# A change to a kernel

A Trainium2 kernel in raw Bass. Each change is traced through the code before it is run; then its result is given, and at the end why.

## The inputs

From the reference program:

~~~python
kernel_name = 'mk_adaln_attn_ffn_d2_seqx_r4_b45e8d'
~~~

The reference program's inputs, by name, type and shape:

~~~text
x: float32 [4, 512, 256]
cond_64: float32 [4, 64]
fside_16xSxS_0: float32 [16, 512, 512]
mask_BxS_bf1: bool [4, 512]
mask_BxS_bk0: bool [4, 512]
L0_cond_g_norm: float32 [256]
L0_cond_Wq: float32 [256, 1024]
L0_cond_Wkv: float32 [256, 128]
L0_cond_q_scale: float32 [64]
L0_cond_k_scale: float32 [64]
L0_cond_null_attn_bias: float32 [16]
L0_cond_w0: float32 [1, 256]
L0_cond_b0: float32 [256]
L0_cond_g0: float32 [256]
L0_cond_w1: float32 [256, 256]
L0_cond_b1: float32 [256]
L0_cond_g1: float32 [256]
L0_cond_w2: float32 [256, 16]
L0_cond_b2: float32 [16]
L0_cond_Wout: float32 [1024, 256]
L0_cond_g_out: float32 [256]
L0_attn_wq: float32 [256, 256]
L0_attn_wk: float32 [256, 256]
L0_attn_wv: float32 [256, 256]
L0_attn_wo: float32 [256, 256]
L0_cond2_wt: float32 [8, 256]
L0_cond2_wg: float32 [8, 64]
L0_cond2_w_gate: float32 [8, 256, 128]
L0_cond2_w_up: float32 [8, 256, 128]
L0_cond2_w_down: float32 [8, 128, 256]
L0_cond2_sw_gate: float32 [256, 256]
L0_cond2_sw_up: float32 [256, 256]
L0_cond2_sw_down: float32 [256, 256]
L0_ffn_w1_w: float32 [1024, 256]
L0_ffn_w1_s: float32 [1024]
L0_ffn_w2_w: float32 [1024, 256]
L0_ffn_w2_s: float32 [1024]
L0_ffn_h1_w: float32 [1024, 1024]
L0_ffn_h1_s: float32 [1024]
L0_ffn_h2_w: float32 [1024, 1024]
L0_ffn_h2_s: float32 [1024]
L0_ffn_w3_w: float32 [256, 1024]
L0_ffn_w3_s: float32 [256]
L1_cond_g_in: float32 [256]
L1_cond_null_attn_bias: float32 [16]
L1_cond_Wq: float32 [256, 1024]
L1_cond_Wkv: float32 [256, 128]
L1_cond_Wo: float32 [1024, 256]
L1_cond_g_out: float32 [256]
L1_attn_wq: float32 [256, 256]
L1_attn_bq: float32 [256]
L1_attn_wk: float32 [256, 256]
L1_attn_bk: float32 [256]
L1_attn_wv: float32 [256, 256]
L1_attn_bv: float32 [256]
L1_attn_wo: float32 [256, 256]
L1_attn_bo: float32 [256]
L1_cond2_wt: float32 [8, 256]
L1_cond2_wg: float32 [8, 64]
L1_cond2_w_gate: float32 [8, 256, 128]
L1_cond2_w_up: float32 [8, 256, 128]
L1_cond2_w_down: float32 [8, 128, 256]
L1_cond2_sw_gate: float32 [256, 256]
L1_cond2_sw_up: float32 [256, 256]
L1_cond2_sw_down: float32 [256, 256]
L1_ffn_attention_mask: float32 [4, 1, 1024, 1024]
L1_ffn_position_ids: int32 [4, 1024]
L1_ffn_router_w: float32 [256, 1]
L1_ffn_router_b: float32 [1]
L1_ffn_wq: float32 [256, 256]
L1_ffn_wk: float32 [256, 256]
L1_ffn_wv: float32 [256, 256]
L1_ffn_wo: float32 [256, 256]
L1_ffn_w1: float32 [256, 1024]
L1_ffn_w2: float32 [1024, 256]
L1_ffn_ln1: float32 [256]
L1_ffn_ln2: float32 [256]
~~~

## The kernel

This version passes the check below. Parts that the changes do not touch are left out, as marked.

~~~python
from contextlib import ExitStack
import numpy as np
import concourse.bass as bass
from concourse import mybir
ALU = mybir.AluOpType
ACT = mybir.ActivationFunctionType
AX = mybir.AxisListType
F32 = mybir.dt.float32
BF16 = mybir.dt.bfloat16
U8 = mybir.dt.uint8
F32R = mybir.dt.float32r
I32 = mybir.dt.int32
U32 = mybir.dt.uint32
P = 128
B = 4
S = 512
# ... lines 17 to 19 left out
H = 16
# ... lines 21 to 37 left out
        self.engine, self.sem, self.n = engine, sem, 0
# ... lines 39 to 71 left out
        ins = dve.bn_stats(st[:, t, :], src(t))
    link(ins)
    for t in range(tiles):
        ins = dve.bn_aggr(mv[:, t, :], st[:, t, :])
# ... lines 76 to 83 left out
def cond_tiles(nc, ctx, layer):
    sb = lambda n, s, d=F32: ctx.enter_context(nc.sbuf_tensor(f"ca{layer}_" + n, s, d))
# ... lines 86 to 97 left out
    w.update({
# ... lines 99 to 101 left out
        "sc": sb("sc", [P, 4]), "qr": sb("qr", [P, 2, DH]),
# ... lines 103 to 105 left out
def load_cond(sp, a, w, tmp, sm):
# ... lines 107 to 110 left out
    for half in range(2):
        part = slice(half * DH, half * DH + DH)
# ... lines 113 to 123 left out
    link = Chain(dve, sm["cw_chain"])
# ... lines 125 to 133 left out
def spread_null_value(engine, w):
    for half in range(2):
        part = slice(half * DH, half * DH + DH)
# ... lines 137 to 143 left out
def key_sums(dve, w, prod, c):
    for s in range(SETS):
        ins = dve.tensor_reduce(w["wn"][:, c, :].rearrange("p (j c) -> p j c", j=4)[:, :, 2 * s:2 * s + 2],
                                prod[:, 512 * s:512 * s + 512].rearrange("p (j e d) -> p j e d", j=4, d=DH), AX.X, ALU.add)
    return ins
def table_tiles(pr, pt, Q1):
    spare = [pt[:, :, :, :].rearrange("p e t k -> p (e t k)"), pr[:, :, :, :].rearrange("p a e k -> p (a e k)"),
# ... lines 151 to 159 left out
    r.update(w1=take(1, DC, D), w2=take(1, DC, H), tab=take(1, NPOS)[0:H], b2=take(1, 1)[0:H])
    r.update(st=take(1, NP, 6), mv=take(1, NP, 2), ve=take(1, NP), rstd=take(1, NP))
    r.update(xst=take(1, B * NT, 6), xve=take(1, B * NT), square=take(1, DH))
    r.update(prod0=take(2, INNER), prod1=take(2, INNER), selectors=take(2, MC, P))
# ... lines 164 to 171 left out
def cond_attention(nc, env, w, layer, later=None, gated=None):
    L0 = layer == 0
    X, PS, ident, a, hTs = env["X"], env["PS"], env["ident"], env["dram"], env["hTs"]
    U = MC * NT
    N = B * U
    with ExitStack() as ctx:
        sb = lambda n, s, d=F32: ctx.enter_context(nc.sbuf_tensor(f"cb{layer}_" + n, s, d))
        sm = Sems(ctx, nc, COND_SEMS + (TABLE_SEMS if L0 else ""))
# ... lines 180 to 192 left out
        pr, pt = sb("pr", [P, 2, 2, S]), sb("pt", [P, 2, NT, S])
        if L0:
            sc = sb("sc", [P, 3, 2, S])
# ... lines 196 to 201 left out
            r = table_tiles(pr, pt, QT[1])
# ... lines 203 to 215 left out
        def biases(v, e):
            b, u, m, t = at(v)
            return sc[:, v % 3, e, 0:width(t)] if L0 else bias[:, m % 2, e, packed(t):packed(t) + width(t)]
        def tensor_program(pe):
# ... lines 220 to 286 left out
            def scores(v):
# ... lines 288 to 295 left out
                for e in range(2):
                    part = slice(DH * e, DH * e + DH)
# ... lines 298 to 300 left out
            def turn(v):
                b, u, m, t = at(v)
                for e in range(2):
# ... lines 304 to 306 left out
                    for j in range(t + 1):
                        ins = pe.transpose(PS[:, bank, j * P:j * P + P], pr[:, v % 2, e, j * P:j * P + P], ident)
                    ins.then_inc(ring.filled(("p", v, e)), 1)
            def values(b, m):
# ... lines 311 to 315 left out
                for j in range(NT):
                    for e in range(2):
                        part = slice(DH * e, DH * e + DH)
# ... lines 319 to 493 left out
        def vector_program(dve):
            link = Chain(dve, sm["ca_chain"])
            def normalise_x(b):
                for t in range(NT):
                    i = b * NT + t
                    ins = dve.tensor_scalar(xn[:, t, :], X[:, i, :], mv[:, i, 0:1], rstd[:, i:i + 1], ALU.subtract, ALU.mult)
# ... lines 500 to 507 left out
            def keys_values(b):
# ... lines 509 to 514 left out
                if L0:
                    link(dve.tensor_tensor(k2[:, :, :], k, k, ALU.mult))
                    dve.tensor_reduce(ks[:, :], k2[:, :, :], AX.X, ALU.add).then_inc(sm["ca_ks"], 1)
# ... lines 518 to 592 left out
            def null_difference(b):
                dve.wait_ge(sm["ca_D"], U * (b + 1))
                dve.tensor_tensor(pn[:, :, :], nm[:, b % 2], sneg[:, b % 2], ALU.subtract).then_inc(sm["ca_pd"], 1)
# ... lines 596 to 611 left out
            def out_normalised(b):
                dve.wait_ge(sm["ca_ostd"], b + 1)
                link(dve.reciprocal(orstd[:, :], ove[:, :]))
                for t in range(NT):
                    ins = dve.tensor_scalar(ob[:, t, :], ob[:, t, :], omv[:, t, 0:1], orstd[:, t:t + 1], ALU.subtract,
# ... lines 617 to 623 left out
            def last_normalised(t):
                dve.wait_ge(sm["ca_ostd"], B + t)
                link(dve.reciprocal(orstd[:, t:t + 1], ove[:, t:t + 1]))
                dve.tensor_scalar(ob[:, t, :], ob[:, t, :], omv[:, t, 0:1], orstd[:, t:t + 1], ALU.subtract,
# ... lines 628 to 632 left out
            def block_sums(b, c):
                ring.wait_emptied(dve, ("h", b, c))
                dve.tensor_reduce(gated["sums"][:, c, b, :], hTs[:, b * DC + c, :].rearrange("p (n k) -> p n k", k=64), AX.X, ALU.add)
            def last_row_statistics():
                for t in range(NT):
                    ins = dve.bn_stats(st[:, t, :], X[:, (B - 1) * NT + t, :])
# ... lines 639 to 648 left out
            def hidden_rows(layer):
# ... lines 650 to 652 left out
                for t in range(NP):
                    dve.scalar_tensor_tensor(out=r["h"][:, t, :], in0=r["h"][:, t, :], scalar=r["mv"][:, t, 0:1],
                                             in1=r["g1" if layer else "g0"], op0=ALU.subtract,
# ... lines 656 to 666 left out
            def row_statistics(lo, hi, loaded):
                dve.wait_ge(sm[loaded], 16)
                for i in range(lo, hi):
                    ins = dve.bn_stats(r["xst"][:, i, :], X[:, i, :])
# ... lines 671 to 675 left out
            def null_key_square():
# ... lines 677 to 680 left out
                dve.tensor_reduce(w["sc"][:, 1:2], r["square"], AX.X, ALU.add).then_inc(sm["cw_sum"], 1)
            def null_key():
                dve.wait_ge(sm["cw_root"], 1)
                link(dve.tensor_scalar(w["sc"][:, 2:3], w["sc"][:, 2:3], 1e-12, None, ALU.max))
                link(dve.reciprocal(w["sc"][:, 3:4], w["sc"][:, 2:3]))
                link(dve.tensor_scalar(w["kn"][:, :], w["kn"][:, :], w["sc"][:, 3:4], None, ALU.mult))
# ... lines 687 to 822 left out
            if later:
                dve.wait_ge(env["loads"]["kw_in"], 12 * 16)
                dve.tensor_tensor(later["bkp"][:, :, :], later["bk"][:, :].unsqueeze(2).to_broadcast([P, CH, 2]),
                                  later["parity"][:, :].unsqueeze(1).to_broadcast([P, CH, 2]), ALU.mult)
# ... lines 827 to 879 left out
        def scalar_program(act):
# ... lines 881 to 898 left out
            def exponential(v):
# ... lines 900 to 904 left out
                for e in range(2):
                    k = place(2 * m + e)
                    ins = act.activation(pr[:, v % 2, e, 0:n], biases(v, e), ACT.Exp,
# ... lines 908 to 918 left out
            def null_exponential(b):
                act.wait_ge(sm["ca_pd"], b + 1)
                act.activation(pn[:, :, :], pn[:, :, :], ACT.Exp).then_inc(sm["ca_pn"], 1)
# ... lines 922 to 950 left out
            if L0:
# ... lines 952 to 957 left out
                act.activation(w["sc"][:, 2:3], w["sc"][:, 1:2], ACT.Sqrt).then_inc(sm["cw_root"], 1)
# ... lines 959 to 1023 left out
        def sync_program(sp):
# ... lines 1025 to 1031 left out
            if L0:
# ... lines 1033 to 1037 left out
                load("xs_first", X[:, 0:NT, :], a["x"][0].rearrange("(t p) d -> p t d", p=P))
# ... lines 1039 to 1057 left out
                load("xs_in", X[:, NT:, :], a["x"][1:].rearrange("b (t p) d -> p (b t) d", p=P))
# ... lines 1059 to 1088 left out
HC = 4
# ... lines 1090 to 1093 left out
    sb = lambda n, s, d=F32: ctx.enter_context(nc.sbuf_tensor("ga_" + n, s, d))
# ... lines 1095 to 1130 left out
def gated_attention(nc, env, w):
    X, PS, ident, hTs = env["X"], env["PS"], env["ident"], env["hTs"]
    UNITS = 2 * NT
    LAST = UNITS * GROUPS
    with ExitStack() as ctx:
        sb = lambda n, s, d=F32: ctx.enter_context(nc.sbuf_tensor("gb_" + n, s, d))
        sm = Sems(ctx, nc, GATED_SEMS)
# ... lines 1138 to 1154 left out
        rows = lambda g: slice(32 * g, 32 * g + 32)
        first_bank = lambda x: 2 * (x % 2) if x < UNITS else 0
        last_bank = lambda i: 0 if i % 2 else 2
        chunk = lambda n: slice(n % HC * P, n % HC * P + P)
        heads = lambda n: slice(n % HC * HC, n % HC * HC + HC)
        spread = lambda x: x.rearrange("p t (g o d) -> p t g o d", g=HC, o=2)
        staged = {"wq": w["q8"], "wk": w["k8"]}
        def tensor_program(pe):
            def means(name):
                bank = ring.put(pe, name)
                for ch in range(DC):
                    for c in range(DC):
                        ins = pe.matmul(PS[:, bank, ch * B * NB:(ch + 1) * B * NB], w[name][:, c, ch * P:ch * P + P],
                                        hm[:, c, :, :].rearrange("p b n -> p (b n)"), start=(c == 0), stop=(c == DC - 1))
                ins.then_inc(ring.filled(name), 1)
            def block_scores(b):
                bank = ring.put(pe, ("bs", b))
                pe.wait_ge(sm["gt_kd"], b + 1)
                for ch in range(DC):
                    ins = pe.matmul(PS[0:NB, bank, ch * 2 * P:ch * 2 * P + 2 * P], qm[:, ch, b, :], kd[:, ch, :], start=True,
# ... lines 1175 to 1390 left out
        def vector_program(dve):
# ... lines 1392 to 1409 left out
            def gates(b):
# ... lines 1411 to 1418 left out
                dve.tensor_reduce(gdiag[:, :], gd[:, :, :], AX.X, ALU.add).then_inc(sm["gt_gd"], 1)
# ... lines 1420 to 1432 left out
            def block_maxima(n, i):
# ... lines 1434 to 1436 left out
                dve.tensor_reduce(bmax[:, n % 2, t, g:g + 2, 0:NB],
                                  PS[:, bank:bank + 2, :].rearrange("p g (n k) -> p g n k", k=64), AX.X, ALU.max)\
                   .then_inc(sm["gt_M"], 1)
            def maxima(n):
# ... lines 1441 to 1445 left out
                dve.tensor_reduce(negated, bmax[:, n % 2], AX.X, ALU.max, negate=True).then_inc(sm["gt_nm"], 1)
# ... lines 1447 to 1465 left out
            def chosen_blocks(n):
                bank = ring.take(dve, ("aT", n))
                most = PS[:, bank, P:P + 2]
                link(dve.tensor_reduce(most, PS[:, bank, 0:P].rearrange("p (e k) -> p e k", k=64), AX.X, ALU.max))
                dve.scalar_tensor_tensor(out=sel[:, :, :], in0=most.unsqueeze(1).to_broadcast([P, NT * HC, 2]),
# ... lines 1471 to 1491 left out
            def project_out(b, k):
                bank = ring.take(dve, ("wo", b, k))
                x = X[:, b * NT + 2 * k:b * NT + 2 * k + 2, :]
# ... lines 1495 to 1533 left out
        def scalar_program(act):
# ... lines 1535 to 1548 left out
            def gate_rows(n):
                bank = ring.take(act, ("gate", n))
                if n == 0:
                    for g in range(HC):
                        part = slice(32 * g, 32 * g + AD)
# ... lines 1554 to 1557 left out
            def project_values(b, k):
# ... lines 1559 to 1563 left out
                for o in range(2):
                    part = slice(64 * o, 64 * o + 64)
                    ins = act.activation(Vb[part, b % 2, 2 * k:2 * k + 2, :, o, :], src[part], ACT.Copy)
                ins.then_inc(ring.emptied(("v", b, k)), 1)
            def shifted(n):
                act.wait_ge(sm["gt_a"], n + 1)
                act.activation(aa[:, n % 3], aa[:, n % 3], ACT.Exp).then_inc(sm["gt_ae"], 1)
            def probabilities(n, i):
# ... lines 1572 to 1577 left out
                act.activation(pt[:, n % 2, g:g + 2, t, :], PS[:, bank:bank + 2, :], ACT.Exp)\
# ... lines 1579 to 1712 left out
NE = 8
# ... lines 1714 to 1720 left out
    sb = lambda n, s, d=F32: ctx.enter_context(nc.sbuf_tensor(f"ex{layer}_" + n, s, d))
# ... lines 1722 to 1732 left out
def load_experts(sp, a, w, sm, layer):
    pre = f"L{layer}_cond2_"
    for es, sem in ((slice(0, 2), "ex_first"), (slice(2, NE), "ex_more")):
# ... lines 1736 to 1748 left out
    sb = lambda n, s, d=F32: ctx.enter_context(nc.sbuf_tensor("ff_" + n, s, d))
# ... lines 1750 to 1774 left out
def expert_layer(nc, env, layer, wr, sel, later=None, out=None):
    L0 = layer == 0
    X, PS, ident, a = env["X"], env["PS"], env["ident"], env["dram"]
    with ExitStack() as ctx:
        sb = lambda n, s, d=F32: ctx.enter_context(nc.sbuf_tensor(f"eb{layer}_" + n, s, d))
        sm = Sems(ctx, nc, EXPERT_SEMS + (FFN_SEMS if L0 else CHOICE_SEMS))
# ... lines 1781 to 1783 left out
        lg, sc, pri, s1, s2, sc2 = (sb(n, [P, NT, NE]) for n in ("lg", "sc", "pri", "s1", "s2", "sc2"))
        mx, su, m1, m2, pm = (sb(n, [P, NT]) for n in ("mx", "su", "m1", "m2", "pm"))
# ... lines 1786 to 1825 left out
        with nc.Block() as block:
            def tensor_program(pe):
                def turn_x(b, c):
                    bank = mixed.put(pe, ("x", b, c))
                    for t in range(NT):
                        ins = pe.transpose(PS[:, bank, t * P:t * P + P], X[:, b * NT + t, c * P:c * P + P], ident)
# ... lines 1832 to 2075 left out
                def token_scores(ring, q, pair):
                    groups = (2 * pair, 2 * pair + 1)
                    banks = [ring.put(pe, ("S", q, gg)) for gg in groups]
                    if pair == 0:
                        at(("qkT", q)).wait_emptied(pe, ("qkT", q))
                    for ch in range(HC):
                        for gg, bank in zip(groups, banks):
                            part = slice(32 * gg, 32 * gg + 32)
                            ins = pe.matmul(PS[0:R, bank, ch * R:ch * R + R], qkT[part, 0, ch, :], qkT[part, 1, ch, :],
                                            start=True, stop=True, tile_position=(32 * gg, 0))
                            if ch == HC - 1:
# ... lines 2087 to 2134 left out
                def back_to_rows(ring, q):
                    for half in range(2):
                        bank = ring.put(pe, ("sc", q, half))
# ... lines 2138 to 2144 left out
                        ins.then_inc(ring.filled(("sc", q, half)), 1)
# ... lines 2146 to 2271 left out
            def vector_program(dve):
# ... lines 2273 to 2285 left out
                def route_start(b):
# ... lines 2287 to 2291 left out
                    link(dve.tensor_reduce(mx[:, :], lg[:, :, :], AX.X, ALU.max))
                    dve.tensor_tensor(lg[:, :, :], lg[:, :, :], wide(mx), ALU.subtract).then_inc(sm["ex_ready"], 1)
                def pick(scores, top, chosen):
                    link(dve.tensor_reduce(top[:, :], scores[:, :, :], AX.X, ALU.max))
                    link(dve.tensor_tensor(pri[:, :, :], scores[:, :, :], wide(top), ALU.is_equal))
                    link(dve.tensor_tensor(pri[:, :, :], pri[:, :, :], first, ALU.mult))
                    link(dve.tensor_reduce(pm[:, :], pri[:, :, :], AX.X, ALU.max))
                    link(dve.tensor_tensor(chosen[:, :, :], pri[:, :, :], wide(pm), ALU.is_equal))
                def route_first(b):
                    dve.wait_ge(sm["ex_exp"], b + 1)
                    link(dve.tensor_reduce(su[:, :], lg[:, :, :], AX.X, ALU.add))
                    link(dve.reciprocal(su[:, :], su[:, :]))
                    link(dve.tensor_tensor(sc[:, :, :], lg[:, :, :], wide(su), ALU.mult))
                    pick(sc, m1, s1)
                def route_second(b):
                    link(dve.tensor_scalar(sc2[:, :, :], s1[:, :, :], -1.0, 1.0, ALU.mult, ALU.add))
                    link(dve.tensor_tensor(sc2[:, :, :], sc2[:, :, :], sc[:, :, :], ALU.mult))
                    link(dve.tensor_tensor(sc2[:, :, :], sc2[:, :, :], s1[:, :, :], ALU.subtract))
                    pick(sc2, m2, s2)
                def route_end(b):
# ... lines 2312 to 2315 left out
                    link(dve.tensor_tensor(s1[:, :, :], s1[:, :, :], sc[:, :, :], ALU.mult))
                    dve.tensor_tensor(comb[:, :, 0:NE], s1[:, :, :], wide(m1), ALU.mult)
                    dve.tensor_tensor(comb[:, :, 32:CR], s1[:, :, :], wide(m1), ALU.mult).then_inc(sm["ex_comb"], 1)
                def copy_weights(b):
# ... lines 2320 to 2322 left out
                    dve.tensor_tensor(cT[32:CR, :], PS[32:CR, bank, :], cT[32:CR, :].bitcast(F32),
                                      ALU.subtract).then_inc(mixed.emptied(("cT", b)), 1)
# ... lines 2325 to 2348 left out
                def halves(step, j):
                    part = slice(2 * j, 2 * j + 2)
                    return [[right(step, i, n)[:, part, :] for n in range(2)] for i in range(2)], part
                def first_sums(b, step, j):
# ... lines 2353 to 2359 left out
                    dve.tensor_tensor(T1(b)[:, part, :], B_[0][1], B_[0][0], ALU.subtract).then_inc(sm["st_T1"], 1)
                    dve.wait_ge(sm["st_T1"], 2 * (2 * b + step - 1) + j + 1)
                    dve.tensor_tensor(T2[:, part, :], B_[1][1], T1(b)[:, part, :], ALU.subtract).then_inc(sm["st_T2"], 1)
                def third_sum(b, step, j):
                    B_, part = halves(step, j)
                    dve.tensor_tensor(B_[0][1], B_[1][1], B_[0][1], ALU.subtract).then_inc(sm["st_T3"], 1)
                def fourth_sum(b, step, j):
# ... lines 2367 to 2371 left out
                    dve.tensor_tensor(T4[:, part, :], B_[1][0], T2[:, part, :], ALU.subtract).then_inc(sm["st_T4"], 1)
# ... lines 2373 to 2437 left out
                def add_out(b, i):
# ... lines 2439 to 2448 left out
                    xv = X[:, b * NT + 2 * half:b * NT + 2 * half + 2, :]
                    dve.tensor_tensor(xv, xv, ot[:, :, :], ALU.add).then_inc(sm["ff_x"], 1)
                def row_statistics(b):
                    for t in range(NT):
                        ins = dve.bn_stats(later["st"][:, t, :], X[:, b * NT + t, :])
# ... lines 2454 to 2464 left out
                def own_weights():
                    choose(dve.tensor_tensor(own[:, :, :], wb[:, :].rearrange("p (t k) -> p t k", k=P),
                                             ident.unsqueeze(1).to_broadcast([P, NT, P]), ALU.mult))
                    choose(dve.tensor_reduce(wc[:, :], own[:, :, :], AX.X, ALU.add))
# ... lines 2469 to 2485 left out
                def angles():
# ... lines 2487 to 2493 left out
                    tok(dve.tensor_scalar(n[:, :, :], n[:, :, :], MAGIC, None, ALU.subtract))
# ... lines 2495 to 2527 left out
                def rope(q):
# ... lines 2529 to 2541 left out
                    dve.tensor_tensor(qp[:, :, 0:HD], ta[:, 0], tb[:, 0], ALU.subtract)
                    dve.tensor_tensor(qp[:, :, HD:AD], ta[:, 1], tb[:, 1], ALU.add).then_inc(sm["rb_rope"], 1)
                def token_scores(q):
# ... lines 2545 to 2554 left out
                    tok(dve.tensor_reduce(mxs[:, :], sT[:, :, :], AX.X, ALU.max))
                    dve.tensor_tensor(sT[:, :, :], sT[:, :, :], mxs[:, :].unsqueeze(2).to_broadcast([R, H, R]),
                                      ALU.subtract).then_inc(sm["rb_sub"], 1)
# ... lines 2558 to 2577 left out
                def kept_rows(q):
                    for t in range(q * NT, q * NT + NT):
                        ins = dve.scalar_tensor_tensor(out=Y[:, t, 0:D], in0=Y[:, t, 0:D], scalar=rest[:, t:t + 1],
                                                       in1=X[:, t, :], op0=ALU.mult, op1=ALU.add)
                    tok(ins)
                def back_to_rows(q):
                    for half in range(2):
                        item = ("sc", q, half)
# ... lines 2586 to 2602 left out
                for b in range(B if L0 else 0):
# ... lines 2604 to 2636 left out
                    if not more:
# ... lines 2638 to 2640 left out
                        done = slice(0, (B - 1) * NT)
# ... lines 2642 to 2733 left out
            def scalar_program(act):
# ... lines 2735 to 2737 left out
                def exponential(b):
                    act.wait_ge(sm["ex_ready"], b + 1)
                    act.activation(lg[:, :, :], lg[:, :, :], ACT.Exp).then_inc(sm["ex_exp"], 1)
# ... lines 2741 to 2811 left out
                def token_exponential(q):
                    act.wait_ge(sm["rb_sub"], q + 1)
                    act.activation(sT[:, :, :], sT[:, :, :], ACT.Exp).then_inc(sm["rb_exp"], 1)
# ... lines 2815 to 2910 left out
            def pool_program(pool):
                for step in (1, 2):
                    pool.wait_ge(sm[f"ff_h{step}in"], 16)
                    h = wf[f"h{step}"]
                    pool.tensor_tensor(h[:, 0:KH, S:2 * S], h[:, 0:KH, 0:S], h[:, 0:KH, S:2 * S],
                                       ALU.subtract).then_inc(sm["st_S3"], 1)
                pool.wait_ge(sm["st_S3"], 2)
                pool.wait_ge(sm["ex_rowof"], 1)
                for n in range(4 * B):
# ... lines 2920 to 2923 left out
                    pool.tensor_tensor(S2[:, :, :], left(step, x, 1, 1), left(step, x, 1, 0), ALU.subtract).then_inc(sm["st_S"], 1)
# ... lines 2925 to 2930 left out
                    pool.tensor_tensor(S4, left(step, x, 0, 1), S2[:, :, :], ALU.subtract).then_inc(sm["st_S"], 1)
# ... lines 2932 to 2941 left out
            def sync_program(sp):
# ... lines 2943 to 2947 left out
                    load_cond(sp, a, later, tmp, sm)
                else:
                    routed_loads(sp, a, wr)
                    sp.dma_start(numbers[:, :], a["c_mask_rows"]).then_inc(sm["rc_numbers"], 16)
                    for b in range(B):
                        sp.dma_start(pi[:, b, :], a["L1_ffn_position_ids"][b * P:b * P + P, :]).then_inc(sm["rc_pos"], 16)
                    o4 = out.rearrange("b (t p) d -> b p t d", p=P)
                    for b in range(B):
                        for half in range(2):
                            at(("sc", b, half)).wait_emptied(sp, ("sc", b, half))
                            t0 = 2 * half
                            sp.dma_start(o4[b][:, t0:t0 + 2, :], Y[:, b * NT + t0:b * NT + t0 + 2, 0:D])\
                              .then_inc(sm["rb_store"], 16)
                    sp.wait_ge(sm["rb_store"], 16 * 2 * B)
            block.tensor(tensor_program)
            block.vector(vector_program)
            block.scalar(scalar_program)
            block.gpsimd(pool_program if L0 else rows_of_mask)
            block.sync(sync_program)
        nc.all_engine_barrier(sems_to_clear=sm.all)
CH = 2
HR = 8
def chunked_tiles(nc, ctx):
    sb = lambda n, s, d=F32: ctx.enter_context(nc.sbuf_tensor("cc_" + n, s, d))
    w = {"wq": sb("wq", [P, DC, D]), "wk": sb("wk", [P, DC, D]), "wv": sb("wv", [P, DC, D]),
         "wo": sb("wo", [P, DC, D]), "bq": sb("bq", [P, CH]), "bk": sb("bk", [P, CH]), "bv": sb("bv", [P, D]),
         "bo": sb("bo", [P, D]), "parity": sb("parity", [P, 2]), "group": sb("group", [P, HR]),
         "head_rows": sb("head_rows", [H * NT, D]), "later": sb("later", [P, NT, NT]),
         "bkp": sb("bkp", [P, CH, 2]), "bvh": sb("bvh", [H * NT, D])}
    return w
def load_chunked(sp, a, w, sm):
    for n in ("wq", "wk", "wv", "wo"):
        sp.dma_start(w[n][:, :, :], a["L1_attn_" + n].rearrange("(c p) n -> p c n", p=P)).then_inc(sm["kw_in"], 16)
    for n in ("bv", "bo"):
        sp.dma_start(w[n][:, :], a["L1_attn_" + n].unsqueeze(0).to_broadcast([P, D])).then_inc(sm["kw_in"], 16)
    for n in ("bq", "bk"):
        sp.dma_start(w[n][:, :], a["L1_attn_" + n]).then_inc(sm["kw_in"], 16)
    for n in ("parity", "group", "head_rows"):
        sp.dma_start(w[n][:, :], a["c_" + n]).then_inc(sm["kw_in"], 16)
    sp.dma_start(w["later"][:, :, :], a["c_later"]).then_inc(sm["kw_in"], 16)
CHUNKED_SEMS = ("cc_chain cc_S cc_sub cc_exp cc_zero cc_ones cc_hm cc_hr cc_kb cc_xbo cc_isub cc_iexp cc_ai cc_vm "
                "cc_t_full0 cc_t_full1 cc_t_free0 cc_t_free1 cc_m_full0 cc_m_full1 cc_m_free0 cc_m_free1")
def chunked_attention(nc, env, w):
    X, PS, ident, hTs = env["X"], env["PS"], env["ident"], env["hTs"]
    N = B * NT
    VW = 32
    with ExitStack() as ctx:
        sb = lambda n, s, d=F32: ctx.enter_context(nc.sbuf_tensor("cd_" + n, s, d))
        sm = Sems(ctx, nc, CHUNKED_SEMS)
        q, k = sb("q", [P, 2, CH, S]), sb("k", [P, 2, CH, 2, S])
        V = sb("V", [P, 2, NT, H, VW])
        hm, hr = sb("hm", [P, B, DC, NT]), sb("hr", [P, B, DC, H, NT])
        kmb, kb = sb("kmb", [P, CH, B, NT]), sb("kb", [P, CH * B, HR, NT])
        si, ai = sb("si", [P, NT, H, NT]), sb("ai", [P, NT, H, NT])
        mi, ri = sb("mi", [P, NT, H]), sb("ri", [P, NT, H])
        aiT, vm = sb("aiT", [H * NT, 2, S]), sb("vm", [H * NT, 2, D])
        mx = sb("mx", [P, H])
        sc, pr, pt = sb("sc", [P, 2, HC, 4 * P]), sb("pr", [P, 2, HC, 4 * P]), sb("pt", [P, 4, S])
        A = sb("A", [P, 2, S])
        rden, O, OT = sb("rden", [P, H]), sb("O", [P, 2, NT, D]), sb("OT", [P, DC, S])
        turned = Ring(sm, "cc_t", (4, 5))
        mixed = Ring(sm, "cc_m", (6, 7))
        bt = lambda s: divmod(s, NT)
        with nc.Block() as block:
            @block.tensor
            def _(pe):
                def project(name, b, ch):
                    bank = mixed.put(pe, (name, b, ch))
                    for c in range(DC):
                        ins = pe.matmul(PS[:, bank, :], w["w" + name][:, c, ch * P:ch * P + P], hTs[:, b * DC + c, :],
                                        start=(c == 0), stop=(c == DC - 1))
                    ins.then_inc(mixed.filled((name, b, ch)), 1)
                def project_values(b, half):
                    bank = mixed.put(pe, ("v", b, half))
                    for e in range(2):
                        t = 2 * half + e
                        for c in range(DC):
                            ins = pe.matmul(PS[:, bank, e * D:e * D + D], hTs[:, b * DC + c, t * P:t * P + P],
                                            w["wv"][:, c, :], start=(c == 0), stop=(c == DC - 1))
                    ins.then_inc(mixed.filled(("v", b, half)), 1)
                def mean_keys():
                    bank = mixed.put(pe, "km")
                    pe.wait_ge(sm["cc_hm"], 1)
                    for ch in range(CH):
                        for c in range(DC):
                            ins = pe.matmul(PS[:, bank, ch * N:ch * N + N], w["wk"][:, c, ch * P:ch * P + P], hm[:, :, c, :],
                                            start=(c == 0), stop=(c == DC - 1))
                    ins.then_inc(mixed.filled("km"), 1)
                def mean_values(b):
                    bank = mixed.put(pe, ("vm", b))
                    if b == 0:
                        pe.wait_ge(sm["cc_hr"], 1)
                    for c in range(DC):
                        ins = pe.matmul(PS[0:H * NT, bank, 0:D], hr[:, b, c].rearrange("p h j -> p (h j)"), w["wv"][:, c, :],
                                        start=(c == 0), stop=(c == DC - 1))
                    ins.then_inc(mixed.filled(("vm", b)), 1)
                def chunk_scores(b):
                    bank = mixed.put(pe, ("si", b))
                    if b == 0:
                        pe.wait_ge(sm["cc_kb"], 1)
                    mixed.wait_emptied(pe, ("q", b, 1))
                    for t in range(NT):
                        for ch in range(CH):
                            o = t * H * NT + ch * HR * NT
                            ins = pe.matmul(PS[:, bank, o:o + HR * NT], q[:, b % 2, ch, t * P:t * P + P],
                                            kb[:, ch * B + b].rearrange("p r j -> p (r j)"), start=True, stop=True)
                    ins.then_inc(mixed.filled(("si", b)), 1)
                def turn_chunk_weights(b):
                    bank = mixed.put(pe, ("aiT", b))
                    pe.wait_ge(sm["cc_ai"], b + 1)
                    for t in range(NT):
                        ins = pe.transpose(PS[0:H * NT, bank, t * P:t * P + P], ai[:, t].rearrange("p h j -> p (h j)"), ident)
                    ins.then_inc(mixed.filled(("aiT", b)), 1)
                def scores(s):
                    b, t = bt(s)
                    if t == 0:
# ... lines 3064 to 3070 stand in the diff
                            ins = pe.matmul(PS[:, g, ch * 2 * P:ch * 2 * P + 2 * P], q[part, b % 2, ch, t * P:t * P + P],
                                            k[part, b % 2, ch, :, t * P:t * P + P], start=True, stop=True,
                                            tile_position=(32 * g, 0))
# ... lines 3074 to 3081 stand in the diff
                def values(s):
                    b, t = bt(s)
                    bank = turned.put(pe, ("A", s))
                    if t == 0:
                        mixed.wait_emptied(pe, ("v", b, 1))
                        if b == 0:
                            pe.wait_ge(sm["cc_ones"], 2)
                    for i in range(HC):
                        turned.wait_emptied(pe, ("p", s, i))
                        for g in range(HC):
                            ins = pe.matmul(PS[32 * g:32 * g + 32, bank, i * P:i * P + P], V[:, b % 2, t, HC * i + g, :],
                                            pt[:, i, g * P:g * P + P], start=True, stop=True, tile_position=(0, 32 * g))
                    ins.then_inc(turned.filled(("A", s)), 1)
                def finish(s):
                    b, t = bt(s)
                    bank = mixed.put(pe, ("R", s))
                    turned.wait_emptied(pe, ("A", s))
                    for i in range(HC):
                        ins = pe.transpose(PS[:, bank, i * P:i * P + P], A[:, s % 2, i * P:i * P + P], ident)
                    ins.then_inc(mixed.filled(("R", s)), 1)
                    bank = mixed.put(pe, ("I", s))
                    mixed.wait_emptied(pe, ("aiT", b))
                    pe.wait_ge(sm["cc_vm"], b + 1)
                    pe.matmul(PS[:, bank, 0:D], aiT[:, b % 2, t * P:t * P + P], vm[:, b % 2, :], start=True,
                              stop=True).then_inc(mixed.filled(("I", s)), 1)
                def turn_out(b, c):
                    bank = mixed.put(pe, ("OT", b, c))
                    mixed.wait_emptied(pe, ("I", b * NT + NT - 1))
                    for t in range(NT):
                        ins = pe.transpose(PS[:, bank, t * P:t * P + P], O[:, b % 2, t, c * P:c * P + P], ident)
                    ins.then_inc(mixed.filled(("OT", b, c)), 1)
                def project_out(b, half):
                    bank = mixed.put(pe, ("out", b, half))
                    mixed.wait_emptied(pe, ("OT", b, 0))
                    mixed.wait_emptied(pe, ("OT", b, 1))
                    for e in range(2):
                        t = 2 * half + e
                        for c in range(DC):
                            ins = pe.matmul(PS[:, bank, e * D:e * D + D], OT[:, c, t * P:t * P + P], w["wo"][:, c, :],
                                            start=(c == 0), stop=(c == DC - 1))
                    ins.then_inc(mixed.filled(("out", b, half)), 1)
                project("q", 0, 0)
                project("q", 0, 1)
                project("k", 0, 0)
                project("k", 0, 1)
                mean_keys()
                scores(0)
                chunk_scores(0)
                project_values(0, 0)
                project_values(0, 1)
                for s in range(N):
                    b, t = bt(s)
                    more = b + 1 < B
                    if s + 1 < N:
                        scores(s + 1)
                    if s:
                        finish(s - 1)
                    turn(s, 0)
                    turn(s, 1)
                    if t == 0:
                        turn_chunk_weights(b)
                    elif more and t < 3:
                        project("k", b + 1, t - 1)
                    turn(s, 2)
                    turn(s, 3)
                    if t == 0:
                        mean_values(b)
                        if more:
                            project("q", b + 1, 0)
                    elif t == 1 and b:
                        turn_out(b - 1, 0)
                    elif t == 2 and b:
                        project_out(b - 1, 0)
                    elif t == 3 and more:
                        project_values(b + 1, 0)
                    values(s)
                    if t == 0 and more:
                        project("q", b + 1, 1)
                    elif t == 1 and b:
                        turn_out(b - 1, 1)
                    elif t == 2:
                        if b:
                            project_out(b - 1, 1)
                        if more:
                            chunk_scores(b + 1)
                    elif t == 3 and more:
                        project_values(b + 1, 1)
                finish(N - 1)
                for c in range(DC):
                    turn_out(B - 1, c)
                for half in range(2):
                    project_out(B - 1, half)
            @block.vector
# ... lines 3175 to 3180 stand in the diff
                                      ALU.mult).then_inc(mixed.emptied(("q", b, ch)), 1)
                def project_values(b, half):
                    bank = mixed.take(dve, ("v", b, half))
                    if b < 2 and half == 0:
                        dve.wait_ge(sm["cc_ones"], b + 1)
                    dve.tensor_tensor(V[:, b % 2, 2 * half:2 * half + 2, :, 0:AD],
                                      PS[:, bank, :].rearrange("p (t h d) -> p t h d", t=2, d=AD),
                                      w["bv"][:, :].rearrange("p (h d) -> p h d", d=AD).unsqueeze(1)
                                      .to_broadcast([P, 2, H, AD]), ALU.add).then_inc(mixed.emptied(("v", b, half)), 1)
                def mean_keys():
                    bank = mixed.take(dve, "km")
                    for ch in range(CH):
                        ins = dve.tensor_scalar(kmb[:, ch].rearrange("p b j -> p (b j)"), PS[:, bank, ch * N:ch * N + N],
                                                w["bk"][:, ch:ch + 1], None, ALU.add)
                    ins.then_inc(mixed.emptied("km"), 1)
                    mixed.wait_emptied(dve, "km")
                    dve.tensor_tensor(kb[:, :, :, :],
                                      kmb[:, :, :, :].rearrange("p c b j -> p (c b) j").unsqueeze(2)
                                      .to_broadcast([P, CH * B, HR, NT]),
                                      w["group"][:, :].unsqueeze(1).unsqueeze(3).to_broadcast([P, CH * B, HR, NT]),
                                      ALU.mult).then_inc(sm["cc_kb"], 1)
                def chunk_scores(b):
                    bank = mixed.take(dve, ("si", b))
                    dve.tensor_tensor(si[:, :, :, :], PS[:, bank, 0:NT * H * NT].rearrange("p (t h j) -> p t h j", t=NT, j=NT),
                                      w["later"][:, :, :].unsqueeze(2).to_broadcast([P, NT, H, NT]),
                                      ALU.add).then_inc(mixed.emptied(("si", b)), 1)
                    mixed.wait_emptied(dve, ("si", b))
                    link(dve.tensor_reduce(mi[:, :, :], si[:, :, :, :], AX.X, ALU.max))
                    dve.tensor_tensor(si[:, :, :, :], si[:, :, :, :], mi[:, :, :].unsqueeze(3).to_broadcast([P, NT, H, NT]),
                                      ALU.subtract).then_inc(sm["cc_isub"], 1)
                def chunk_weights(b):
                    dve.wait_ge(sm["cc_iexp"], b + 1)
                    link(dve.tensor_reduce(ri[:, :, :], si[:, :, :, :], AX.X, ALU.add))
                    link(dve.reciprocal(ri[:, :, :], ri[:, :, :]))
                    if b:
                        mixed.wait_emptied(dve, ("aiT", b - 1))
                    dve.tensor_tensor(ai[:, :, :, :], si[:, :, :, :], ri[:, :, :].unsqueeze(3).to_broadcast([P, NT, H, NT]),
                                      ALU.mult).then_inc(sm["cc_ai"], 1)
                def mean_values(b):
                    bank = mixed.take(dve, ("vm", b))
                    dve.tensor_tensor(vm[:, b % 2, :], PS[0:H * NT, bank, 0:D], w["head_rows"][:, :],
                                      ALU.mult).then_inc(mixed.emptied(("vm", b)), 1)
                    mixed.wait_emptied(dve, ("vm", b))
                    dve.tensor_tensor(vm[:, b % 2, :], vm[:, b % 2, :], w["bvh"][:, :], ALU.add).then_inc(sm["cc_vm"], 1)
# ... lines 3225 to 3234 stand in the diff
                    inside = PS[:, bank, :].rearrange("p (h d) -> p h d", d=VW)
                    ot = O[:, b % 2, t, :].rearrange("p (h d) -> p h d", d=AD)
                    link(dve.reciprocal(rden[:, :], inside[:, :, AD]))
                    dve.tensor_tensor(ot, inside[:, :, 0:AD], rden[:, :].unsqueeze(2).to_broadcast([P, H, AD]),
                                      ALU.mult).then_inc(mixed.emptied(("R", s)), 1)
                    mixed.wait_emptied(dve, ("R", s))
                    bank = mixed.take(dve, ("I", s))
                    dve.tensor_tensor(O[:, b % 2, t, :], O[:, b % 2, t, :], PS[:, bank, 0:D],
                                      ALU.add).then_inc(mixed.emptied(("I", s)), 1)
                def turn_out(b, c):
                    bank = mixed.take(dve, ("OT", b, c))
                    dve.tensor_copy(OT[:, c, :], PS[:, bank, :]).then_inc(mixed.emptied(("OT", b, c)), 1)
                def project_out(b, half):
                    bank = mixed.take(dve, ("out", b, half))
                    if half == 0:
                        dve.wait_ge(sm["cc_xbo"], b + 1)
                    xv = X[:, b * NT + 2 * half:b * NT + 2 * half + 2, :]
                    dve.tensor_tensor(xv, xv, PS[:, bank, :].rearrange("p (t d) -> p t d", d=D),
                                      ALU.add).then_inc(mixed.emptied(("out", b, half)), 1)
                link(dve.tensor_reduce(hm[:, :, :, :].rearrange("p b c j -> p (b c) j"),
                                       hTs[:, :, :].rearrange("p a (j k) -> p a j k", k=P), AX.X, ALU.add))
                dve.tensor_scalar(hm[:, :, :, :], hm[:, :, :, :], 1 / P, None, ALU.mult).then_inc(sm["cc_hm"], 1)
                queries(0, 0)
                queries(0, 1)
                mean_keys()
                shifted(0)
                chunk_scores(0)
                project_values(0, 0)
                project_values(0, 1)
                chunk_weights(0)
                for s in range(N):
                    b, t = bt(s)
                    more = b + 1 < B
                    if s:
                        finish(s - 1)
                    if s + 1 < N:
                        shifted(s + 1)
                    if t == 0:
                        mean_values(b)
                        if more:
                            queries(b + 1, 0)
                            queries(b + 1, 1)
                    elif t == 1 and b:
                        turn_out(b - 1, 0)
                        turn_out(b - 1, 1)
                    elif t == 2:
                        if b:
                            project_out(b - 1, 0)
                            project_out(b - 1, 1)
                        if more:
                            chunk_scores(b + 1)
                    elif t == 3 and more:
                        project_values(b + 1, 0)
                        project_values(b + 1, 1)
                        chunk_weights(b + 1)
                finish(N - 1)
                turn_out(B - 1, 0)
                turn_out(B - 1, 1)
                project_out(B - 1, 0)
                project_out(B - 1, 1)
            @block.gpsimd
            def _(pool):
                for n in range(2):
                    pool.memset(V[:, n], 0.0).then_inc(sm["cc_zero"], 1)
                for n in range(2):
                    pool.wait_ge(sm["cc_zero"], n + 1)
                    pool.memset(V[:, n, :, :, AD], 1.0).then_inc(sm["cc_ones"], 1)
                pool.wait_ge(sm["cc_hm"], 1)
                pool.tensor_copy(hr[:, :, :, :, :].rearrange("p b c h j -> p (b c) h j"),
                                 hm[:, :, :, :].rearrange("p b c j -> p (b c) j").unsqueeze(2)
                                 .to_broadcast([P, B * DC, H, NT])).then_inc(sm["cc_hr"], 1)
                for b in range(B):
                    xv = X[:, b * NT:b * NT + NT, :]
                    pool.tensor_tensor(xv, xv, w["bo"][:, :].unsqueeze(1).to_broadcast([P, NT, D]),
                                       ALU.add).then_inc(sm["cc_xbo"], 1)
            @block.scalar
            def _(act):
                def keys(b, ch):
                    bank = mixed.take(act, ("k", b, ch))
                    for e in range(2):
                        ins = act.activation(k[:, b % 2, ch, e, :], PS[:, bank, :], ACT.Identity,
                                             bias=w["bkp"][:, ch, e:e + 1], scale=w["parity"][:, e:e + 1])
                    ins.then_inc(mixed.emptied(("k", b, ch)), 1)
                def chunk_exponential(b):
# ... lines 3319 to 3326 stand in the diff
                def values(s):
                    bank = turned.take(act, ("A", s))
                    act.activation(A[:, s % 2, :], PS[:, bank, :], ACT.Copy).then_inc(turned.emptied(("A", s)), 1)
                keys(0, 0)
                keys(0, 1)
                exponential(0)
                chunk_exponential(0)
                for s in range(N):
                    b, t = bt(s)
                    more = b + 1 < B
                    turn(s, 0)
                    turn(s, 1)
                    if t == 0:
                        bank = mixed.take(act, ("aiT", b))
                        act.activation(aiT[:, b % 2, :], PS[0:H * NT, bank, :], ACT.Copy)\
                           .then_inc(mixed.emptied(("aiT", b)), 1)
                    elif more and t < 3:
                        keys(b + 1, t - 1)
                    turn(s, 2)
                    turn(s, 3)
                    values(s)
                    if s + 1 < N:
                        exponential(s + 1)
                    if t == 2 and more:
                        chunk_exponential(b + 1)
        nc.all_engine_barrier(sems_to_clear=sm.all)
def routed_weights(nc, env, ctx):
    sb = lambda n, s, d=F32: ctx.enter_context(nc.sbuf_tensor("rw_" + n, s, d))
    w = {n: sb(n, [P, DC, D]) for n in ("wq", "wk", "wv", "wo")}
    w.update(w1=sb("w1", [P, DC, DF]), w2=sb("w2", [P, FC, D]), ln1=sb("ln1", [P, DC]), ln2=sb("ln2", [P, DC]),
             router=sb("router", [P, DC]), router_b=sb("router_b", [P, 1]), ones=sb("ones", [P, S]),
             before=sb("before", [P, NT, S]), ranks=sb("ranks", [P, KSEL]), inv=sb("inv", [P, HD]),
             last=sb("last", [KSEL, P]))
    w["loaded"] = env["loads"]
    return w
def routed_loads(sp, a, w):
    sm = w["loaded"]
    def load(dst, src):
        sp.dma_start(dst, src).then_inc(sm["rw_in"], 16)
    load(w["router"][:, :], a["L1_ffn_router_w"])
    load(w["router_b"][:, :], a["L1_ffn_router_b"].unsqueeze(0).to_broadcast([P, 1]))
    load(w["ones"][:, :], a["c_ones"])
    load(w["before"][:, :, :], a["c_before"])
    load(w["ranks"][:, :], a["c_ranks"])
    load(w["last"][:, :], a["c_last"])
    load(w["inv"][:, :], a["c_inv"])
    load(w["ln1"][:, :], a["L1_ffn_ln1"])
    load(w["ln2"][:, :], a["L1_ffn_ln2"])
    for n in ("wq", "wk", "wv", "wo", "w1", "w2"):
        load(w[n][:, :, :], a["L1_ffn_" + n].rearrange("(c p) n -> p c n", p=P))
TWO_PI = 2 * np.pi
TP_HIGH = 6.28125
# ... lines 3379 to 3381 left out
def program(nc, a, out):
    with ExitStack() as ctx:
        sb = lambda n, s, d=F32: ctx.enter_context(nc.sbuf_tensor(n, s, d))
        env = {"dram": a, "loads": Sems(ctx, nc, "rw_in kw_in gw_in ex_small")}
        env["PS"] = ctx.enter_context(nc.psum_tensor("PS", [P, 8, 512], F32))
        env["X"] = sb("X", [P, B * NT, D])
        env["rel"] = nc.dram_tensor("rel_table", [H, NPOS], F32).ap()
        cI, cCm = sb("ident", [P, P]), sb("causal", [P, P])
        env.update(ident=cI[:, :], head_of=sb("head_of", [P, SETS, 32]), causal=cCm[:, :])
# ... lines 3391 to 3393 left out
        with ExitStack() as hctx:
            env["hTs"] = hctx.enter_context(nc.sbuf_tensor("hTs", [P, B * DC, S], F32))
# ... lines 3396 to 3400 left out
        with ExitStack() as hctx:
            w = cond_tiles(nc, hctx, 1)
            expert_layer(nc, env, 0, None, None, w)
            env["hTs"] = hctx.enter_context(nc.sbuf_tensor("hTs1", [P, B * DC, S], F32))
# ... lines 3405 to 3418 left out
    half, col, s, m = p // DH, np.arange(32), np.arange(SETS), np.arange(MC)
# ... lines 3420 to 3464 left out
def kernel(**inputs):
# ... lines 3466 to 3480 left out
    for name in ("L1_attn_wq", "L1_attn_wk", "L1_attn_bq", "L1_attn_bk"):
        v = host[name].reshape(-1, CH, 2, HC, AD).transpose(0, 1, 3, 2, 4).reshape(-1, D)
        host[name] = v if v.shape[0] > 1 else v.reshape(CH, P).T
# ... lines 3484 to 3495 left out
~~~

## The check

Each version is built for the chip and then run in the instruction-level simulator with its race detector on. The run must end, and the outputs must be finite and agree with the reference within bounds. A version can fail by a data race, a semaphore race, a deadlock, NaN or inf, wrong values, a read of memory that it has not written, or a refusal by the build. The simulator fills memory that was never written with NaN and refuses most reads of bytes that still belong to an earlier tile. The race detector takes semaphore waits and drains, with what follows from them, as order. Queue order serves between TensorE's matmuls and transposes, except in the row-tile case below; on another engine it does not order a compute instruction's write after an earlier compute instruction's read, whatever the distance. It also counts as data races, when nothing orders them, two engines on one PSUM bank and 32-partition quadrant, reads included; two matmuls from different row tiles of one tiling mode into one bank and quadrant; and two Pool instructions in which different Q7 cores both read or both write the same 16 partitions, the cores being counted from each operand's start partition. A wait on an engine's compute instruction covers its earlier compute instructions. Most reads of SBUF or PSUM bytes last written under another tensor's name are refused, padding included.

## Change 1, to the kernel above

~~~diff
--- before.py
+++ after.py
@@ -3064,7 +3064,7 @@
                         mixed.wait_emptied(pe, ("q", b, 1))
                         mixed.wait_emptied(pe, ("k", b, 1))
                     if s:
-                        pe.wait_ge(sm["cc_sub"], s)
+                        pe.wait_ge(sm["cc_sub"], CH * s)
                     for ch in range(CH):
                         for g in range(HC):
                             part = slice(32 * g, 32 * g + 32)
@@ -3074,8 +3074,8 @@
                     ins.then_inc(sm["cc_S"], 1)
                 def turn(s, i):
                     bank = turned.put(pe, ("p", s, i))
-                    if i == 0:
-                        pe.wait_ge(sm["cc_exp"], s + 1)
+                    if i % 2 == 0:
+                        pe.wait_ge(sm["cc_exp"], CH * s + i // 2 + 1)
                     for g in range(HC):
                         ins = pe.transpose(PS[:, bank, g * P:g * P + P], pr[:, s % 2, g, i * P:i * P + P], ident)
                     ins.then_inc(turned.filled(("p", s, i)), 1)
@@ -3175,6 +3175,7 @@
             def _(dve):
                 link = Chain(dve, sm["cc_chain"])
                 s4 = PS[:, 0:HC, :].rearrange("p g (i k) -> p (g i) k", k=P)
+                pair = lambda x, ch: x[:, :, ch * 2 * P:ch * 2 * P + 2 * P].rearrange("p g (i k) -> p g i k", k=P)
                 def queries(b, ch):
                     bank = mixed.take(dve, ("q", b, ch))
                     dve.tensor_scalar(q[:, b % 2, ch, :], PS[:, bank, :], w["bq"][:, ch:ch + 1], 0.25, ALU.add,
@@ -3225,10 +3226,13 @@
                 def shifted(s):
                     dve.wait_ge(sm["cc_S"], s + 1)
                     link(dve.tensor_reduce(mx[:, :], s4, AX.X, ALU.max))
-                    if s >= 2:
-                        dve.wait_ge(sm["cc_exp"], s - 1)
-                    dve.tensor_tensor(sc[:, s % 2].rearrange("p g (i k) -> p (g i) k", k=P), s4,
-                                      mx[:, :].unsqueeze(2).to_broadcast([P, H, P]), ALU.subtract).then_inc(sm["cc_sub"], 1)
+                    most = mx[:, :].rearrange("p (g i) -> p g i", i=4)
+                    for ch in range(CH):
+                        if s >= 2:
+                            dve.wait_ge(sm["cc_exp"], CH * (s - 2) + ch + 1)
+                        dve.tensor_tensor(pair(sc[:, s % 2], ch), pair(PS[:, 0:HC, :], ch),
+                                          most[:, :, 2 * ch:2 * ch + 2].unsqueeze(3).to_broadcast([P, HC, 2, P]),
+                                          ALU.subtract).then_inc(sm["cc_sub"], 1)
                 def finish(s):
                     b, t = bt(s)
                     bank = mixed.take(dve, ("R", s))
@@ -3319,8 +3323,10 @@
                     act.wait_ge(sm["cc_isub"], b + 1)
                     act.activation(si[:, :, :, :], si[:, :, :, :], ACT.Exp).then_inc(sm["cc_iexp"], 1)
                 def exponential(s):
-                    act.wait_ge(sm["cc_sub"], s + 1)
-                    act.activation(pr[:, s % 2], sc[:, s % 2], ACT.Exp).then_inc(sm["cc_exp"], 1)
+                    for ch in range(CH):
+                        act.wait_ge(sm["cc_sub"], CH * s + ch + 1)
+                        half = slice(ch * 2 * P, ch * 2 * P + 2 * P)
+                        act.activation(pr[:, s % 2, :, half], sc[:, s % 2, :, half], ACT.Exp).then_inc(sm["cc_exp"], 1)
                 def turn(s, i):
                     bank = turned.take(act, ("p", s, i))
                     act.activation(pt[:, i, :], PS[:, bank, :], ACT.Copy).then_inc(turned.emptied(("p", s, i)), 1)
~~~

### Trace

1. Hunks in order.
 - `scores`: the wait on `cc_sub` goes from `s` to `CH * s`. It guards PSUM banks 0 to 3.
 - `turn` on PE: the wait on `cc_exp` moves from `i == 0` to each even `i`, with value `CH * s + i // 2 + 1`. It guards `pr`.
 - `pair`: a new view helper taking 256 columns of every `g` as `[P, 4, 2, 128]`.
 - `shifted`: one subtract becomes two, one per `ch`, each with its own `cc_exp` wait and its own `cc_sub` increment. It touches `sc`, `mx` and banks 0 to 3.
 - `exponential`: one ACTIVATE becomes two over `half`, each with a `cc_sub` wait and a `cc_exp` increment. It touches `sc` and `pr`.

2. Constants. `CH = 2` is set before `chunked_tiles`, and `HC = 4`, `P = 128`, `H = 16`, `NT = 512 / 128 = 4`, so `N = B * NT = 16`. Every unit `s` adds 2 to `cc_sub` and 2 to `cc_exp`, and both end at 32. The users of these two semaphores inside the function are the hunks shown: PE `scores` and `turn`, DVE `shifted`, ACT `exponential`. `chunk_exponential` uses `cc_isub` and `cc_iexp`. No wait is left on the old scale.

3. `scores(s)`. Could PE overwrite a bank that DVE still reads? After `shifted(s-1)` the count is `2s`. Trips:
 - s = 1 waits for 2, which is both subtracts of unit 0.
 - s = 8 waits for 16.
 - s = 15 waits for 30.
 
 The preceding reduce of the same unit is earlier on DVE and is covered by the wait on a later DVE instruction. Thus every DVE read of banks 0 to 3 is complete before the next matmul. In the other direction, `dve.wait_ge(sm["cc_S"], s + 1)` is unchanged, with one `cc_S` increment per unit. `pe.wait_ge(sm["cc_sub"], CH * s)` closes the PSUM question. Bank `g` is written only by row tile `32 * g`, so no two row tiles share a bank.

4. PE `turn(s, i)`. The transposes read `pr[:, s % 2, g, i * P:i * P + P]`. For i = 0 and 1 that is columns 0 to 255, written by the ACTIVATE with `ch = 0`, whose increment makes the count `2s + 1`. For i = 2 and 3 it is columns 256 to 511, written by `ch = 1`, count `2s + 2`. The waits are `2s + 1` at i = 0 and `2s + 2` at i = 2:
 - s = 0: 1 and 2.
 - s = 7: 15 and 16.
 - s = 15: 31 and 32.
 
 Odd `i` follows its even neighbour in PE program order, so its half is ready. While PE reads columns 0 to 255, ACT may be writing 256 to 511 of the same slot. The bytes are disjoint for each `g`, since `g` steps 512 elements and the halves are 256 wide. No overlap exists.

5. `pr` written again. ACT writes slot `s % 2` at unit `s`, and PE last read it at unit `s - 2`. In the ACT loop, `exponential(s + 1)` follows `turn(s, 3)`, whose `turned.take(act, ("p", s, 3))` waits for the PE transpose of unit `s`. That covers all earlier PE transposes, those of unit `s - 1` included. Both halves are issued after this point, so the second ACTIVATE is covered too.

6. `sc` written again. `shifted(s)` for `s >= 2` waits for `CH * (s - 2) + ch + 1`. For s = 2 this is 1 before the first half and 2 before the second. For s = 15 it is 27 and 28. The count `2(s-2) + ch + 1` is reached exactly by the ACTIVATE of unit `s - 2`, half `ch`, which was the reader of that half. Meanwhile ACT may be reading the other half, whose bytes differ. For s = 0 and 1 the slots are fresh. This write after read closes per half.

7. `mx`. Could the reduce of unit `s + 1` overwrite `mx` while the second subtract of unit `s` reads it? Queue order on DVE does not order that. The reduce waits for `cc_S >= s + 2`. That increment comes from `scores(s + 1)`, which itself waited for `cc_sub >= 2(s + 1)`, reached only when the second subtract has completed. With s = 0: PE waits for 2, then raises `cc_S` to 2, then DVE reduces. Had PE kept waiting for a smaller count this would be open, but `CH * s` closes it. The read of `mx` after its write is held by `link(dve.tensor_reduce(mx[:, :], ...))`, placed before either subtract. The body of `Chain` is left out, but its call is unchanged and stands ahead of both subtracts.

8. Index agreement. `s4` flattens `(g i)`, so `mx[:, 4g + i]` is the maximum of bank `g`, block `i`. `most` splits `(g i)` with `i=4`, giving `[P, 4, 4]`. For `ch = 1`, `most[:, :, 2:4]` is blocks 2 and 3 of every `g`, and `pair(..., 1)` takes columns 256 to 511, which are blocks 2 and 3. Output, input and scalar block agree. The two halves cover all 512 columns of every `g`, so each of the 2048 elements per partition is written once per unit.

9. Operand legality. `pair` gives steps 512, 128, 1 over counts 4, 2, 128. `most` gives steps 4, 1, 0 over the same counts: three free dimensions. The Trainium skill's page on DVE scalar operands describes the two-tensor layout as three 3-D patterns. The printed `chunk_scores` already uses three free dimensions with a middle step of 0 on `w["later"]`. Only one tensor input is in PSUM, which the Trainium skill's PSUM page allows; the other is `mx` in SBUF. The partition dimension stays alone in first place. The PSUM pattern spans banks 0 to 3 as the original subtract did, and all data is fp32. The ACTIVATE patterns have two free dimensions, 4 by 256. No tensor is added, so space is unchanged.

10. Semaphore order. `cc_sub` is raised only by DVE and `cc_exp` only by ACT. The Trainium skill's PSUM page calls the ScalarE and VectorE queues strict FIFO, and each count names one increment of one engine. Two back-to-back increments without a wait between them also appear in the Pool `memset` pair on `cc_zero`, met there by waits for 1 and 2. The last values are waited for: ACT waits for `cc_sub` 32 and PE for `cc_exp` 32, ahead of the closing barrier.

11. Deadlock. Start: PE `scores(0)` raises `cc_S` to 1, DVE issues both subtracts of unit 0 with no `cc_exp` wait, `cc_sub` reaches 2, and ACT issues both halves. PE at s = 0 issues `scores(1)` after `cc_sub >= 2`, then the turns. Middle, s = 6: DVE `shifted(7)` needs `cc_exp` 11 and 12, both from `exponential(5)`, which ACT issues at the end of its trip 4. DVE has just passed `finish(5)`, which needs results of unit 5 anyway. PE `turn(6, 2)` needs `cc_exp` 14, and ACT issues that ACTIVATE before its own `turn(6, 0)`, so no ring bank is needed first. Last: `shifted(15)` needs 27 and 28, from `exponential(13)`. No wait points forward.

12. Weighing. No fault stands. The riskiest new access is the reduce into `mx` and PE's overwrite of banks 0 to 3 behind the second subtract, closed by `pe.wait_ge(sm["cc_sub"], CH * s)`. Next is the half-slot sharing of `sc` and `pr`, closed by disjoint columns and the per-half counts. The forecast is that the version passes.

Verdict before the run: it passes the check (chance of passing: 95 in 100).

### Result

The version passed the check. It also gave the right result on a Trainium2 chip.

## Why change 1 passed

A near version failed with a data race:

~~~text
PsumBankConflict: PSUM bank conflict (core 0): DVE READ(PS) and the earlier PE WRITE(PS) both use PSUM bank 0, partitions 0-31, and nothing orders them: the earlier instruction is PE instruction #6180 and engine DVE is only synchronized with PE instructions through #6179.
Prior Instruction I-20204 :  PE Matmult out=[dt.float32@PS_set+256:[[4096, 128], [1, 256]]] in=[dt.float32@cd_k_set+1024:[[4096, 32], [512, 2], [1, 128]], dt.float32@cd_q_set+512:[[2048, 32], [1, 128]]] start_tensor_calc=True stop_tensor_calc=True tile_size=(32, 128) tile_position=(0, 0) 
[cut]
~~~

From that version to this one (the hunks that bear on the fault; 2 others are left out):

~~~diff
--- before.py
+++ after.py
@@ -3064,7 +3064,7 @@
                         mixed.wait_emptied(pe, ("q", b, 1))
                         mixed.wait_emptied(pe, ("k", b, 1))
+                    if s:
+                        pe.wait_ge(sm["cc_sub"], CH * s)
                     for ch in range(CH):
-                        if s:
-                            pe.wait_ge(sm["cc_sub"], CH * (s - 1) + ch + 1)
                         for g in range(HC):
                             part = slice(32 * g, 32 * g + 32)
@@ -3072,5 +3072,5 @@
                                             k[part, b % 2, ch, :, t * P:t * P + P], start=True, stop=True,
                                             tile_position=(32 * g, 0))
-                        ins.then_inc(sm["cc_S"], 1)
+                    ins.then_inc(sm["cc_S"], 1)
                 def turn(s, i):
                     bank = turned.put(pe, ("p", s, i))
@@ -3224,11 +3225,12 @@
                     dve.tensor_tensor(vm[:, b % 2, :], vm[:, b % 2, :], w["bvh"][:, :], ALU.add).then_inc(sm["cc_vm"], 1)
                 def shifted(s):
+                    dve.wait_ge(sm["cc_S"], s + 1)
+                    link(dve.tensor_reduce(mx[:, :], s4, AX.X, ALU.max))
+                    most = mx[:, :].rearrange("p (g i) -> p g i", i=4)
                     for ch in range(CH):
-                        dve.wait_ge(sm["cc_S"], CH * s + ch + 1)
-                        link(dve.tensor_reduce(mx[:, ch], pair(PS[:, 0:HC, :], ch), AX.X, ALU.max))
                         if s >= 2:
                             dve.wait_ge(sm["cc_exp"], CH * (s - 2) + ch + 1)
                         dve.tensor_tensor(pair(sc[:, s % 2], ch), pair(PS[:, 0:HC, :], ch),
-                                          mx[:, ch].unsqueeze(3).to_broadcast([P, HC, 2, P]),
+                                          most[:, :, 2 * ch:2 * ch + 2].unsqueeze(3).to_broadcast([P, HC, 2, P]),
                                           ALU.subtract).then_inc(sm["cc_sub"], 1)
                 def finish(s):
~~~

The easiest break was on PSUM banks 0 to 3. The change splits DVE's subtract into two column halves, and each bank holds both halves: `ch` picks columns, `g` picks the bank. A per-half handover would let TensorE refill one half of a bank while DVE still works on the other.

This version keeps the handover whole. `pe.wait_ge(sm["cc_sub"], CH * s)` stands ahead of the `ch` and `g` loops, so unit `s` is written only after both subtracts of unit `s - 1`. One `ins.then_inc(sm["cc_S"], 1)` after both loops, met by `dve.wait_ge(sm["cc_S"], s + 1)`, keeps DVE out until all eight matmuls are done.

The near version waited for `CH * (s - 1) + ch + 1` inside the `ch` loop and raised `cc_S` once per `ch`. Its message names a TensorE write at `PS_set+256`, the second half of bank 0, and a DVE read of bank 0, partitions 0-31, synchronized only through the preceding TensorE instruction. The DVE read is likely the reduce or subtract of the first half. The columns may be disjoint; the rule, from the PSUM page and the message, goes by bank and quadrant.

Only the later stages, `sc` to `pr` in SBUF, are handed over by halves.

The trace in hindsight. The forecast was right. Step 3 decided it: both subtracts complete before TensorE refills the banks, and one `cc_S` increment per unit holds DVE back.

Step 7 says "Had PE kept waiting for a smaller count this would be open". That is false for `mx`. Between the second subtract of unit `s` and the reduce of unit `s + 1`, DVE runs `finish(s - 1)`, or `chunk_scores(0)` when `s` is 0. Each holds a `mixed.wait_emptied(dve, ...)` on a DVE instruction later than that subtract, and such a wait covers the earlier ones. A smaller count, such as `2s + 1` at unit `s + 1`, would open PSUM banks 0 to 3, not `mx`. The step's finding that `mx` is safe stands.

Recounted and correct: `cc_sub` 2, 16 and 30 at s = 1, 8 and 15; `cc_exp` 1, 2, 15, 16, 31 and 32; 27 and 28 for `shifted(15)`.

Step 7 also rests on the unseen body of `Chain` for the read of `mx`. The pass settles that doubt for the simulator, and the legality of the three-free-dimension operands in step 9.

To carry over. When a PSUM consumer is split into column halves, check that TensorE and VectorE still hand over the whole bank and quadrant: disjoint columns of one bank give no protection, while SBUF tiles can be handed over by disjoint halves.
